# A change to a kernel

A Trainium2 kernel in raw Bass. Each change is traced through the code before it is run; then its result is given, and at the end why.

## The kernel

This version passes the check below. Parts that the changes do not touch are left out, as marked.

~~~python
import math
from contextlib import ExitStack
import numpy as np
import concourse.bass as bass
from concourse import mybir
F32 = mybir.dt.float32
BF16 = mybir.dt.bfloat16
F16 = mybir.dt.float16
I32 = mybir.dt.int32
ALU = mybir.AluOpType
ACT = mybir.ActivationFunctionType
AX = mybir.AxisListType.X
P = 128
MAGIC = 12582912.0
LOW = -1.0e38
PAD_LO = 128.0
LN_EPS = 1e-05
class Sizes:
    def __init__(self, x, dst, Wk, Wa, w_time):
        self.N, self.IN = x.shape
        self.E = dst.shape[0]
# ... lines 22 to 24 left out
        self.H = 4
# ... lines 26 to 29 left out
        self.NO = -(-self.N // P)
        self.LAST = self.N - (self.NO - 1) * P
        used = (self.N + self.T * (P - 1)) // P
        self.NBT = -(-used // (2 * self.B)) * 2
        self.NTT = self.NBT * self.B
        self.CN = self.N // P
        self.CE = self.E // P
        self.REST = self.E - self.CE * P
        self.SG = 16
        self.LN = self.SG // 2
        self.CT = -(-(self.CE + (self.REST > 0)) // (2 * self.SG)) * 2 * self.SG
# ... lines 41 to 46 stand in the diff
        self.NT2 = self.NB * 32
        self.VW = self.PROJ + 2 * self.TD
        self.FREE = self.NT - self.E // P
        self.KW = self.PROJ + self.TD
        self.TW = self.KW + self.DK + self.PROJ
        self.REC = 8
        self.ONE, self.OWN, self.LO, self.SRC, self.SLOT = 3, 4, 5, 6, 7
# ... lines 54 to 56 left out
        self.NOW = 3
        self.LATER = self.G - self.NOW
# ... lines 59 to 63 left out
    def link(ins):
        n[0] += 1
        ins.then_inc(sem, 1)
        eng.wait_ge(sem, base + n[0])
# ... lines 68 to 78 left out
    def pb(self, name, shape=(P, 512), dt=F32):
        return self.ctx.enter_context(self.nc.psum_tensor(f"{self.tag}_{name}", list(shape), dt))
# ... lines 81 to 122 left out
def group_nodes(nc, k, S, ntype, slots, w, *params):
    T, NO, CN, NTT, N = S.T, S.NO, S.CN, S.NTT, S.N
# ... lines 125 to 127 left out
    with ExitStack() as ctx:
# ... lines 129 to 136 left out
        st = s.sb("st", [P, 6, T])
        sti = s.sb("sti", [P, T], I32)
# ... lines 139 to 166 left out
        def _(pool):
            last_slot = nc.gpsimd.to_reg(P * NTT - 1)
# ... lines 169 to 175 left out
            for c in range(NO):
                nc.gpsimd.indirect_dma_start(slots, bass.IndirectOffsetOnAxis(addr[:, c:c + 1], 0), ids[:, c:c + 1], None,
                                             bounds_check=last_slot, oob_is_err=False).then_inc(s_scat, 16)
# ... lines 179 to 189 left out
        def _(dve):
# ... lines 191 to 195 left out
            link(nc.vector.tensor_scalar(inval[:], ty[:], float(T), float(1 << 20), ALU.is_ge, ALU.mult))
# ... lines 197 to 203 left out
            link(nc.vector.tensor_copy(st[:, 0, :], place[:, :, NO - 1]))
            link(nc.vector.tensor_tensor(place[:], place[:], col[:], ALU.subtract))
            link(nc.vector.tensor_tensor(st[:, 1, :], st[:, 0, :], place[:, :, 0], ALU.subtract))
# ... lines 207 to 241 left out
def project(nc, k, S, x, w, table, joint):
    H, DK, PROJ, T, KC, B, NBT, N, IN = S.H, S.DK, S.PROJ, S.T, S.KC, S.B, S.NBT, S.N, S.IN
    TAIL = PROJ - (H - 1) * DK
    WN, QO = S.TW, S.KW
    RB = 4
    RK = 3
    with ExitStack() as ctx:
# ... lines 249 to 255 left out
        s_wq, s_clr, s_xT, s_xTc, s_p, s_kv, s_turn, s_dve, s_x = [
            s.sem(n) for n in ("wq", "clr", "xT", "xTc", "p", "kv", "turn", "dve", "x")]
        s_g = [s.sem(f"g{h}") for h in range(RB)]
        s_sc = [s.sem(f"sc{h}") for h in range(RK)]
        block = ctx.enter_context(nc.Block())
        @block.sync
        def _(sp):
            sp.dma_start(joint[:, S.OUT:], x).then_inc(s_x, 16)
            for h in range(RK):
                sp.wait_ge(s_sc[h], 16 * B * ((NBT + RK - 1 - h) // RK))
            sp.wait_ge(s_x, 16)
        @block.gpsimd
        def _(pool):
            last_node = nc.gpsimd.to_reg(N - 1)
            def gathers(n):
                if n >= RB:
                    pool.wait_ge(s_xT, 2 * (n - RB + 1))
                    pool.sem_inc(s_turn, 1)
# ... lines 274 to 280 left out
            pool.sem_inc(s_turn, 1)
            for n in range(RB - 1):
                gathers(n)
            for n in range(NBT):
                if n + RB - 1 < NBT:
                    gathers(n + RB - 1)
                for j in range(B):
                    pool.wait_ge(s_kv, n * B + j + 1)
                    pool.sem_inc(s_turn, 1)
                    nc.gpsimd.indirect_dma_start(table, bass.IndirectOffsetOnAxis(k.nodes[:, n * B + j:n * B + j + 1], 0), kv[n % RK][:, j, :], None,
                                                 bounds_check=last_node, oob_is_err=False).then_inc(s_sc[n % RK], 16)
        @block.tensor
        def _(pe):
# ... lines 294 to 305 left out
            for n in range(NBT):
# ... lines 307 to 309 left out
                for j in range(B):
# ... lines 311 to 314 left out
                    for c in range(KC):
                        last = nc.tensor.matmul(pP[j][:, 0:WN], xT[n % 2][:, j, c * P:(c + 1) * P],
                                                W[:].rearrange("p c t n -> p c (t n)")[:, c, bass.ds(types[j] * WN, WN)],
# ... lines 318 to 328 left out
        def _(dve):
            link, _ = chain(dve, s_dve)
            dve.wait_ge(s_w, 16 * (3 * KC + 3))
            for to, of in ((W, Wqr), (bias, bqr)):
# ... lines 333 to 340 left out
                if to is W:
# ... lines 342 to 344 left out
            for n in range(NBT):
                types = tile_types(nc, k, S, nc.vector, n)
                if n >= RK:
                    dve.wait_ge(s_sc[n % RK], 16 * B * (n // RK))
                for j in range(B):
                    dve.wait_ge(s_p, n * B + j + 1)
                    nc.vector.tensor_tensor(kv[n % RK][:, j, :], pP[j][:, 0:WN], flat[:, bass.ds(types[j] * WN, WN)], ALU.add).then_inc(s_kv, 1)
def one_hots(nc, S, k, oh_lo, oh_hi, piece, ramp_hi, par, col):
    for d in range(2):
        nc.vector.tensor_tensor(oh_lo[:, par, d], bc(piece[:, d, 0, bass.ds(col, S.SG)], 1, P), k.ramp16[:], ALU.is_equal)
        last = nc.vector.tensor_tensor(oh_hi[:, par, d], bc(piece[:, d, 1, bass.ds(col, S.SG)], 1, S.NO), ramp_hi[:], ALU.is_equal)
    return last
def sort_edges(nc, k, S, src, dst, edge_attr, recs, otile1, bys):
    CT, SG, NO = S.CT, S.SG, S.NO
    with ExitStack() as ctx:
# ... lines 360 to 373 left out
        place_edges(nc, k, S, recs, bys, tails, own, piece, inval, ln, ramp_hi, oh_lo, oh_hi, tri, sel, block4, base)
def count_owners(nc, k, S, src, dst, edge_attr, recs, otile1, tails, own, piece, inval, ln, ramp_hi, oh_lo, oh_hi, tri, sel, block4, base):
    CT, CE, REST, SG, NO, NT = S.CT, S.CE, S.REST, S.SG, S.NO, S.NT
# ... lines 377 to 380 left out
    with ExitStack() as ctx:
# ... lines 382 to 388 left out
        st = s.sb("st", [P, 5, NO])
        sti = s.sb("sti", [P, NO], I32)
# ... lines 391 to 397 left out
        s_in, s_ea, s_dve, s_c, s_oh, s_h, s_hc, s_o, s_oc, s_ot, s_rec, s_pad, s_prep = [
            s.sem(n) for n in ("in", "ea", "dve", "c", "oh", "h", "hc", "o", "oc", "ot", "rec", "pad", "prep")]
        block = ctx.enter_context(nc.Block())
        @block.sync
        def _(sp):
            sp.wait_ge(s_c, 1)
            for d, a in enumerate((dst, src)):
                sp.dma_start(raw[:, d, 0:CE], a[0:CE * P].rearrange("(p c) -> p c", p=P)).then_inc(s_in, 16)
                if REST:
                    sp.dma_start(raw[0:REST, d, CE:CE + 1], a[CE * P:].unsqueeze(1)).then_inc(s_in, 16)
            sp.wait_ge(s_c, 2)
            sp.dma_start(ea[:, 0:CE, :], edge_attr[0:CE * P, :].rearrange("(p c) f -> p c f", p=P)).then_inc(s_ea, 16)
            if REST:
                sp.dma_start(ea[0:REST, CE, :], edge_attr[CE * P:, :]).then_inc(s_ea, 16)
# ... lines 412 to 420 left out
        def _(act):
            act.wait_ge(s_ea, 32 if REST else 16)
# ... lines 423 to 440 left out
        def _(dve):
# ... lines 442 to 448 left out
            nc.vector.memset(padrec[:, :, S.LO:S.LO + 1], PAD_LO)
            nc.vector.memset(padrec[:, :, S.SLOT:S.SLOT + 1].bitcast(I32), 1 << 24).then_inc(s_rec, 1)
            link(nc.vector.tensor_scalar(st[:, 0, :], k.ramp[:, 0:NO], float(P), None, ALU.mult))
            link(nc.vector.tensor_copy(ramp_hi[:], bc(st[:, 0, :], 2, SG)))
            dve.wait_ge(s_in, 64 if REST else 32)
# ... lines 454 to 457 left out
            link(nc.vector.tensor_scalar(inval[:], own[:, 0, :], 100.0 * P, float(1 << 20), ALU.is_ge, ALU.mult))
            with dve.Fori(0, NG // 2) as i:
                for par in range(2):
                    dve.wait_ge(s_h, 2 * i + par)
                    one_hots(nc, S, k, oh_lo, oh_hi, piece, ramp_hi, par, (2 * i + par) * SG).then_inc(s_oh, 1)
            dve.wait_ge(s_h, NG + 1)
            for d in range(2):
                last = nc.vector.tensor_copy(hs[:, d].rearrange("p l o -> p (l o)"), pH[d][:, 0:LN * NO])
            link(last)
            nc.vector.tensor_reduce(tot[:], hs[:].rearrange("p d l o -> p d o l"), op=ALU.add, axis=AX).then_inc(s_hc, 1)
# ... lines 468 to 476 stand in the diff
                                                    op0=ALU.mult, op1=ALU.add))
                for n in range(1, LN):
                    link(nc.vector.tensor_tensor(base[:, d, n, :], base[:, d, n - 1, :], hs[:, d, n - 1, :], ALU.add))
                link(nc.vector.tensor_tensor(junk[:], st[:, 3, :], k.ident[:, 0:NO], ALU.mult))
                link(nc.vector.tensor_reduce(stc[:, d:d + 1], junk[:], op=ALU.add, axis=AX))
                dve.wait_ge(s_prep, 1)
                nc.vector.tensor_scalar(ge[:], ramp_ti[:], stc[0:NO, d:d + 1], None, ALU.is_ge).then_inc(s_oc, 1)
                if d:
                    link(nc.vector.tensor_scalar(tails[:], st[0:1, 2, :], -2.0, 0.0, ALU.add, ALU.max))
# ... lines 486 to 491 left out
        def _(pe):
# ... lines 493 to 495 left out
            with pe.Fori(0, NG // 2) as i:
# ... lines 497 to 512 left out
def place_edges(nc, k, S, recs, bys, tails, own, piece, inval, ln, ramp_hi, oh_lo, oh_hi, tri, sel, block4, base):
    CT, SG, NO, NT, REC, LN = S.CT, S.SG, S.NO, S.NT, S.REC, S.LN
# ... lines 515 to 517 left out
    with ExitStack() as ctx:
# ... lines 519 to 539 left out
        s_stage, s_oh, s_rowp, s_rows, s_tps, s_tlo, s_l, s_selr, s_addr, s_link, s_turn, s_rec, s_whole = [
            s.sem(n) for n in ("stage", "oh", "rowp", "rows", "tps", "tlo", "l", "selr", "addr", "link", "turn", "rec", "whole")]
# ... lines 542 to 547 left out
        def _(sp):
            rows_of = bys.rearrange("(p c) f -> p c f", p=P)
            sp.wait_ge(s_none, 2)
            sp.dma_start(rows_of[:, NT - S.FREE:NT, :], bc(none[:], 1, S.FREE)).then_inc(s_clear, 16)
            for o in range(0, NO, 7):
                n = min(7, NO - o)
                _, at = nc.values_load_multi_w_load_instructions(
                    tails[0:1, o:o + n], engines=[nc.sync.engine], min_val=0, max_val=NT - 2,
                    skip_runtime_bounds_check_because="an owner's last tiles")
                for i, c in enumerate(at):
                    sp.wait_ge(s_clear, 16 * (o + i + 1))
                    sp.dma_start(rows_of[:, bass.ds(c, 2), :], bc(none[:], 1, 2)).then_inc(s_clear, 16)
            sp.wait_ge(s_clear, 16 * (NO + 1))
        @block.scalar
        def _(act):
            def stage(g, par):
                nc.scalar.activation(own_g[:, par], own[:, :, bass.ds(g * SG, SG)], ACT.Copy)
                nc.scalar.activation(piece_g[:, par, 0:4 * SG].rearrange("p (d a t) -> p d a t", d=2, a=2), piece[:, :, :, bass.ds(g * SG, SG)], ACT.Copy).then_inc(s_stage, 1)
# ... lines 566 to 578 left out
            def body(g, par, i, more):
# ... lines 580 to 583 left out
                nc.scalar.activation(rec[:, par, :, 0:3], ln[:, bass.ds(g * SG, SG), :], ACT.Copy)
                nc.scalar.activation(rec[:, par, :, S.OWN], own[:, 0, bass.ds(g * SG, SG)], ACT.Copy)
                nc.scalar.activation(rec[:, par, :, S.LO], piece[:, 0, 0, bass.ds(g * SG, SG)], ACT.Copy)
                nc.scalar.activation(rec[:, par, :, S.SRC], own[:, 1, bass.ds(g * SG, SG)], ACT.Copy).then_inc(s_rec, 1)
# ... lines 588 to 647 left out
        def _(dve):
# ... lines 649 to 654 left out
            PER = 5
            def owner_rows(g, par):
                dve.wait_ge(s_rowp, g + 1)
                nc.vector.tensor_tensor(rows[:, par], bc(pR[0:64, 0, :], 1, 4), block4[:], ALU.mult).then_inc(s_rows, 1)
            def low_parts(d, n):
                dve.wait_ge(s_cur[d], n + 1)
                nc.vector.scalar_tensor_tensor(out=cur[:, d, 1, :], in0=pC[d][:, 0:LO], scalar=0.25, in1=cur[:, d, 0, :],
                                               op0=ALU.mult, op1=ALU.subtract).then_inc(s_low[d], 1)
# ... lines 663 to 666 left out
            def body(g, par, i, more):
                link, n_link = chain(dve, s_link, g * PER)
                for u in range(U):
                    d, half, n = u % 2, u // 2, U * g + u
                    for b in range(2):
                        dve.wait_ge(s_b[b], n + 1)
                        for t in range(4):
                            c = half * LN + 4 * b + t
                            last = nc.vector.scalar_tensor_tensor(
                                out=junk[:, b, t, :], in0=pB[b][:, t, :], scalar=own_g[:, par, d, c:c + 1], in1=tri[:],
                                op0=ALU.is_equal, op1=ALU.mult, accum_out=below[:, par, d, c:c + 1])
# ... lines 678 to 684 left out
                    nc.vector.tensor_tensor(prod[:, u % 2], pL[u % 2][:, 0:LO].rearrange("p (t o) -> p t o", t=LN),
                                            oh_hi[:, par, d, :, half * LN:(half + 1) * LN].rearrange("p o t -> p t o"),
                                            ALU.mult).then_inc(s_selr, 1)
# ... lines 688 to 692 left out
                link(nc.vector.scalar_tensor_tensor(out=slot_i[:], in0=found[:, par], scalar=4.0, in1=below[:, par], op0=ALU.mult, op1=ALU.add))
                nc.vector.tensor_scalar(slot_l[:], slot_i[:], P - 1, None, ALU.bitwise_and)
                link(nc.vector.tensor_scalar(slot_i[:], slot_i[:], 7, None, ALU.logical_shift_right))
                link(nc.vector.scalar_tensor_tensor(out=slot[:], in0=slot_l[:], scalar=float(NT), in1=slot_i[:], op0=ALU.mult, op1=ALU.add))
                dve.wait_ge(s_scat[par], i * (16 * SG))
                link(nc.vector.tensor_tensor(addr[:, par], slot[:], bc(inval[:, bass.ds(g * SG, SG)], 1, 2), ALU.add))
                nc.vector.tensor_copy(rec[:, par, :, S.SLOT].bitcast(I32), addr[:, par, 1, :]).then_inc(s_addr, 1)
                assert n_link[0] == PER, n_link
            in_turns(dve, NG, body)
        @block.gpsimd
        def _(pool):
            last_slot = nc.gpsimd.to_reg(P * NT - 1)
            def body(g, par, i, more):
                pool.wait_ge(s_rec, g + 1)
                pool.wait_ge(s_addr, g + 2)
                pool.sem_inc(s_turn, 1)
                for t in range(SG):
                    nc.gpsimd.indirect_dma_start(recs, bass.IndirectOffsetOnAxis(addr[:, par, 0, t:t + 1], 0),
                                                 rec[:, par, t, :], None, bounds_check=last_slot,
# ... lines 712 to 715 left out
def angle_table(nc, k, S, s, w_time, b_time, blk):
    G, TD, REC = S.G, S.TD, S.REC
# ... lines 718 to 734 left out
    def _(dve):
        link, _ = chain(dve, s_dve)
        link(nc.vector.memset(blk[:], 0.0))
        dve.wait_ge(s_w, 32)
        link(nc.vector.tensor_scalar(wb[:, 0:2 * TD], wb[:, 0:2 * TD], 1.0 / (2 * math.pi), None, ALU.mult))
        nc.vector.tensor_scalar(bq[:].rearrange("p (a b) -> p a b", a=3), bc(wb[:, TD:2 * TD], 1, 3), 0.25, None, ALU.add).then_inc(s_blk, 1)
def ring(j, size):
    return j % size
def turn_of(i, j, size, period):
# ... lines 744 to 750 stand in the diff
    QT = DK - TD
    F3 = 3 * TD
    HG = G // 2
    XT = HG * F3
    RW = TD + S.TW + TD
    RQ = TD + S.KW
    R = 3
    PER = 12
    TAIL = NS - NS // PER * PER
    NOW = S.NOW
    assert TAIL >= 4
    with ExitStack() as ctx:
# ... lines 763 to 767 left out
        row = [s.sb(f"row{n}", [P, G, RW]) for n in range(R)]
        kc = [s.sb(f"kc{n}", [P, G, DK + KE]) for n in range(2)]
        pb = [s.sb(f"pb{n}", [P, G, RC]) for n in range(R)]
# ... lines 771 to 774 left out
        oh = s.sb("oh", [P, P, G], BF16)
# ... lines 776 to 782 left out
        pU = [pX[:, 0:XT].rearrange("p (t f) -> p t f", f=F3), s.pb("pU", [P, HG, F3])[:]]
        (s_tab, s_oh, s_ot, s_otc, s_gat, s_ev, s_own, s_att, s_dve, s_sco, s_clr, s_turn, s_lob, s_of, s_lt, s_ltc, s_sin, s_sinv, s_q) = [
            s.sem(n) for n in ("tab", "oh", "ot", "otc", "gat", "ev", "own", "att", "dve", "sco", "clr", "turn", "lob", "of",
                               "lt", "ltc", "sin", "sinv", "q")]
        s_u, s_tu, s_fr, s_as = [[s.sem(f"{n}{h}") for h in range(2)] for n in ("u", "tu", "fr", "as")]
        s_row, s_v, s_mid, s_fwd = [[s.sem(f"{n}{h}") for h in range(R)] for n in ("row", "v", "mid", "fwd")]
# ... lines 789 to 792 left out
        def rounds(eng, step):
            with eng.Fori(0, NS // PER) as i:
                for j in range(PER):
                    step(PER * i + j, i, j, 4)
            for j in range(TAIL):
                step(NS - TAIL + j, NS // PER, j, TAIL - 1 - j)
        @block.sync
        def _(sp):
            def records(n, j):
                q = ring(j, 4)
                sp.dma_start(rec[q][:], recs_v[:, bass.ds(n * G, G), :]).then_inc(s_rec[q], 16)
# ... lines 804 to 811 left out
            def step(n, i, j, left):
                h, q = ring(j, 2), ring(j, R)
                if left >= 4:
                    sp.wait_ge(s_own, n + 1)
                    records(n + 4, j + 4)
                sp.wait_ge(s_sinv, n + 1)
                sp.dma_start(spill[:, bass.ds(n * G, G), :], row[q][:, :, 0:2 * TD + PROJ]).then_inc(s_v[q], 16)
                sp.wait_ge(s_att, n + 1)
                sp.dma_start(runs[:, bass.ds(n * G, G), :], at[h][:]).then_inc(s_as[h], 16)
                sp.wait_ge(s_sco, n + 1)
                sp.dma_start(mid[:, bass.ds(n * G + NOW, S.LATER), :], pb[q][:, NOW:G, :]).then_inc(s_mid[q], 16)
            rounds(sp, step)
            for h in range(2):
                sp.wait_ge(s_as[h], 16 * (NS // 2))
            for q in range(R):
                sp.wait_ge(s_v[q], 16 * (-(-(NS - q) // R)))
                sp.wait_ge(s_mid[q], 16 * (-(-(NS - q) // R)))
        @block.gpsimd
        def _(pool):
            last_slot = nc.gpsimd.to_reg(P * S.NT - 1)
            def gathers(n, i, j):
                q = ring(j, R)
                pool.wait_ge(s_of, n + 1)
                pool.wait_ge(s_v[q], 16 * turn_of(i, j, R, PER))
                pool.sem_inc(s_turn, 1)
                for t in range(G):
                    nc.gpsimd.indirect_dma_start(row[q][:, t, TD:TD + S.TW], None, table,
                                                 bass.IndirectOffsetOnAxis(of[q][:, t:t + 1], 0)).then_inc(s_row[q], 16)
            def scatters(n, q):
                pool.wait_ge(s_sco, n + 1)
                pool.sem_inc(s_turn, 1)
                for t in range(NOW):
                    forward(nc, S, pb[q], t, bys, last_slot).then_inc(s_fwd[q], 16)
            def step(n, i, j, left):
                if left >= 2:
                    pool.wait_ge(s_sco, n)
                    gathers(n + 2, i, j + 2)
                scatters(n, ring(j, R))
            gathers(0, 0, 0)
            gathers(1, 0, 1)
            rounds(pool, step)
            for q in range(R):
                pool.wait_ge(s_fwd[q], 16 * NOW * (-(-(NS - q) // R)))
        @block.scalar
        def _(act):
            def lows(n, i, j):
                q = ring(j, 4)
                act.wait_ge(s_rec[q], 16 * (turn_of(i, j, 4, PER) + 1))
                act.wait_ge(s_oh, n - 1 if not isinstance(n, int) else max(n - 1, 0))
                nc.scalar.activation(lob[ring(j, 2)][:], rec[q][:, :, S.LO], ACT.Copy).then_inc(s_lob, 1)
            def sources(n, i, j):
                q = ring(j, R)
                act.wait_ge(s_row[q], 16 * G * turn_of(i, j, R, PER))
                nc.scalar.activation(of[q][:], rec[ring(j, 4)][:, :, S.SRC], ACT.Copy).then_inc(s_of, 1)
            def owners(n, i, j):
                h, q, r = ring(j, 2), ring(j, 4), ring(j, R)
                act.wait_ge(s_mid[r], 16 * turn_of(i, j, R, PER))
                act.wait_ge(s_fwd[r], 16 * NOW * turn_of(i, j, R, PER))
                act.wait_ge(s_as[h], 16 * turn_of(i, j, 2, PER))
# ... lines 871 to 873 left out
            def whole_turns(n):
                act.wait_ge(s_sinv, n)
                for u in range(2):
                    act.wait_ge(s_u[u], n + 1)
                    act.wait_ge(s_fr[u], n)
                    nc.scalar.activation(frac[:, u * HG:(u + 1) * HG, :], pU[u], ACT.Copy, bias=MAGIC).then_inc(s_tu[u], 1)
# ... lines 880 to 897 left out
            def cosines(n, i, j):
                h, q = ring(j, 2), ring(j, R)
                r = row[q]
# ... lines 901 to 903 left out
                act.wait_ge(s_row[q], 16 * G * (turn_of(i, j, R, PER) + 1))
# ... lines 905 to 907 left out
            def step(n, i, j, left):
                if left >= 1:
                    whole_turns(n + 1)
                    owners(n + 1, i, j + 1)
                    gathered(n + 1, j + 1)
                if left >= 3:
                    lows(n + 3, i, j + 3)
                    sources(n + 3, i, j + 3)
                if left >= 2:
                    transposed(n + 2, j + 2)
                if left >= 1:
                    cosines(n + 1, i, j + 1)
                    queries(n + 1, j + 1)
# ... lines 921 to 934 left out
        def _(pe):
            def transposes(n, i, j):
# ... lines 937 to 939 left out
                pe.wait_ge(s_rec[q], 16 * (turn_of(i, j, 4, PER) + 1))
# ... lines 941 to 951 left out
            def gathers(n, j):
                _, tiles = nc.values_load_multi_w_load_instructions(
# ... lines 954 to 964 left out
            def step(n, i, j, left):
                if left >= 1:
                    angles(n + 1)
                    gathers(n + 1, j + 1)
                if left >= 2:
                    transposes(n + 2, i, j + 2)
# ... lines 971 to 977 left out
        def _(dve):
# ... lines 979 to 981 left out
            def own_one_hots(n, j):
# ... lines 983 to 985 left out
                nc.vector.tensor_tensor(oh[:], bc(lob[h][:], 1, P), k.ramp16[:, :, 0:G], ALU.is_equal).then_inc(s_oh, 1)
            def parts_of_turns(n):
                dve.wait_ge(s_sinv, n)
                for u in range(2):
                    dve.wait_ge(s_tu[u], n + 1)
                    part = frac[:, u * HG:(u + 1) * HG, :]
                    nc.vector.scalar_tensor_tensor(out=part, in0=part, scalar=MAGIC, in1=pU[u],
                                                   op0=ALU.subtract, op1=ALU.subtract).then_inc(s_fr[u], 1)
            def step(n, i, j, left):
                h, q = ring(j, 2), ring(j, R)
                link, n_link = chain(dve, s_dve, n * 3)
                if left >= 2:
                    own_one_hots(n + 2, j + 2)
                if left >= 1:
                    parts_of_turns(n + 1)
                c = kc[h]
                rq = row[q][:, :, RQ:RQ + DK]
                re = row[q][:, :, RW - TD:RW]
                rk = row[q][:, :, RQ + DK:RW].rearrange("p t (h f) -> p t h f", h=H)
                ck = c[:, :, DK:DK + KE].rearrange("p t (h f) -> p t h f", h=H)
                dve.wait_ge(s_sin, n + 1)
                dve.wait_ge(s_own, n + 1)
                dve.wait_ge(s_ev, (n + 1) * G)
                nc.vector.tensor_copy(pQ[1][:, :, 0:QT], rq[:, :, 0:QT])
                nc.vector.tensor_tensor(pQ[1][:, :, QT:DK], rq[:, :, QT:DK], re, ALU.add)
                dve.wait_ge(s_q, n + 1)
                link(nc.vector.tensor_tensor(pQ[0][:, :, QT:DK], pQ[0][:, :, QT:DK], c[:, :, DK + PROJ:DK + KE], ALU.add))
                link(nc.vector.tensor_tensor(rk, rk, bc(pQ[0][:], 2, H), ALU.mult))
                nc.vector.tensor_reduce(at[h][:, :, 0:H], rk, op=ALU.add, axis=AX).then_inc(s_att, 1)
                link(nc.vector.tensor_tensor(ck, ck, bc(pQ[1][:], 2, H), ALU.mult))
                nc.vector.tensor_reduce(pb[q][:, :, S.SC:S.SC + H], ck, op=ALU.add, axis=AX).then_inc(s_sco, 1)
                assert n_link[0] == 3
# ... lines 1018 to 1020 left out
            rounds(dve, step)
def forward(nc, S, pb, t, bys, last_slot):
    return nc.gpsimd.indirect_dma_start(bys, bass.IndirectOffsetOnAxis(pb[:, t, S.SLOTC:S.SLOTC + 1].bitcast(I32), 0), pb[:, t, :], None,
                                        bounds_check=last_slot, oob_is_err=False)
def softmax(nc, k, S, d, att_d, keys, alpha_d, mid=None, bys=None):
    TP, SPn, H, NT2 = S.TP, S.SP, S.H, S.NT2
    C = TP * P
    SCALE = 1.0 / math.sqrt(S.DK)
    with ExitStack() as ctx:
# ... lines 1030 to 1033 left out
        key = s.sb("key", [SPn, C + 2])
# ... lines 1035 to 1043 left out
        pF = s.pb("pF")
        s_in, s_a, s_dve, s_sub, s_exp, s_c, s_t, s_e, s_f, s_k, s_x = [
            s.sem(n) for n in ("in", "a", "dve", "sub", "exp", "c", "t", "e", "f", "k", "x")]
        if bys is not None:
            s_turn = s.sem("turn")
            pb = [s.sb(f"pb{n}", [P, S.LATER, S.RC]) for n in range(8)]
            s_pb, s_sc = [[s.sem(f"{n}{j}") for j in range(8)] for n in ("pb", "sc")]
# ... lines 1051 to 1054 left out
        def _(sp):
            kv = keys.rearrange("t e -> (t e)")
            sp.wait_ge(s_k, 1)
            sp.dma_start(key[:, 1:C + 1], kv[0:SPn * C].rearrange("(p c) -> p c", p=SPn)).then_inc(s_in, 16)
            if SPn > 1:
                with nc.allow_non_contiguous_dma(reason="one word of each partition"):
                    sp.dma_start(key[1:SPn, 0:1], kv[0:SPn * C].rearrange("(p c) -> p c", p=SPn)[0:SPn - 1, C - 1:C]).then_inc(s_in, 16)
                    sp.dma_start(key[0:SPn - 1, C + 1:C + 2], kv[0:SPn * C].rearrange("(p c) -> p c", p=SPn)[1:SPn, 0:1]).then_inc(s_in, 16)
# ... lines 1063 to 1077 left out
        def _(pe):
# ... lines 1079 to 1081 left out
            for n in range(2):
# ... lines 1083 to 1086 left out
                nc.tensor.transpose(pF[0:SPn, 0:H], src, k.ident[0:H, 0:H]).then_inc(s_f, 1)
        @block.gpsimd
        def _(pool):
            if bys is not None:
                last_slot = nc.gpsimd.to_reg(P * S.NT - 1)
                for n in range(S.AHEAD):
                    pool.wait_ge(s_pb[n % 8], 16 * (n // 8 + 1))
                    pool.sem_inc(s_turn, 1)
                    for t in range(S.LATER):
                        forward(nc, S, pb[n % 8], t, bys, last_slot).then_inc(s_sc[n % 8], 16)
                for n in range(8):
                    pool.wait_ge(s_sc[n], 16 * S.LATER * (S.AHEAD // 8))
        @block.scalar
        def _(act):
            if bys is not None:
                for n in range(S.AHEAD):
                    if n >= 8:
                        act.wait_ge(s_sc[n % 8], 16 * S.LATER * (n // 8))
                    nc.scalar.dma_start(pb[n % 8][:], mid[:, n * S.G + S.NOW:(n + 1) * S.G, :]).then_inc(s_pb[n % 8], 16)
# ... lines 1106 to 1109 left out
        def _(dve):
            link, _ = chain(dve, s_dve)
            link(nc.vector.memset(zero[:], 0.0))
            link(nc.vector.memset(key[:, 0:1], -2.0))
            nc.vector.memset(key[:, C + 1:C + 2], -2.0).then_inc(s_k, 1)
            dve.wait_ge(s_in, 16 * NIN)
            link(nc.vector.tensor_tensor(run[:], key[:, 1:C + 2], key[:, 0:C + 1], ALU.is_equal))
            link(nc.vector.tensor_scalar(low[:], run[:, 0:C], -LOW, LOW, ALU.mult, ALU.add))
            link(nc.vector.tensor_scalar(stop[:], run[:, 1:C + 1], -1.0, 1.0, ALU.mult, ALU.add))
# ... lines 1119 to 1124 left out
            def scans(n, back, data0, src, dst, form, first, op0, op1):
# ... lines 1126 to 1136 left out
                link(nc.vector.tensor_copy(cin[:], pF[0:SPn, 0:H]))
# ... lines 1138 to 1140 left out
            def last_of_run(n):
                for h in range(H):
                    last = nc.vector.tensor_tensor(m[:, h, :], m[:, h, :], stop[:], ALU.mult)
                link(last)
                scans(n, True, run[:, 1:C + 1], m, v, 1, 0.0, ALU.mult, ALU.add)
            scans(0, False, low[:], a, m, 0, LOW, ALU.add, ALU.max)
            last_of_run(1)
# ... lines 1148 to 1158 stand in the diff
    pK = [s.pb(f"pK{n}", [P, 4, P]) for n in range(2)]
    s_r, s_dve, s_sp, s_key, s_t, s_c, s_kt, s_kc, s_o = [s.sem(n) for n in ("r", "dve", "sp", "key", "t", "c", "kt", "kc", "o")]
    block = s.ctx.enter_context(nc.Block())
    loads = [list(range(b, min(b + 4, NB))) for b in range(0, NB, 4)]
    keyed = [list(range(b, min(b + 4, NK))) for b in range(0, NK, 4)]
    def width(n):
        return min(P, NB * 32 - n * P)
# ... lines 1166 to 1172 stand in the diff
                sp.dma_start(keys[b * P:b * P + width(b), :], keyT[0:width(b), b, :]).then_inc(s_o, 16)
        v = att_d.rearrange("(b t) h e -> (t h) b e", t=32)
        for n, bs in enumerate(loads):
            sp.wait_ge(s_c, n + 1)
            sp.dma_start(v[:, bs[0]:bs[0] + len(bs), :], attT[:, bs[0]:bs[0] + len(bs), :]).then_inc(s_o, 16)
        sp.wait_ge(s_o, 16 * (NK + len(loads)))
    @block.vector
    def _(dve):
        if load is not None:
            dve.wait_ge(s_r, 16)
# ... lines 1183 to 1195 stand in the diff
        for n, bs in enumerate(keyed):
            if n >= 2:
                pe.wait_ge(s_kc, n - 1)
            for j, b in enumerate(bs):
                last = nc.tensor.transpose(pK[n % 2][0:width(b), j, :], key[:, b * P:b * P + width(b)], k.ident[:])
            last.then_inc(s_kt, 1)
        pe.wait_ge(s_sp, 1)
        for n, bs in enumerate(loads):
            if n >= 2:
                pe.wait_ge(s_c, n - 1)
            for j, b in enumerate(bs):
                last = nc.tensor.transpose(pA[n % 2][:, j, :], att[:, b * 32:(b + 1) * 32, :].rearrange("p t h -> p (t h)"), k.ident[:])
# ... lines 1208 to 1218 left out
def weights(nc, k, S, d, alpha_d, al, tiles=None, of=None):
    NB, H = S.NB, S.H
    with ExitStack() as ctx2:
        s2 = Scope(nc, ctx2, f"al{d}")
        alT = s2.sb("alT", [P, NB, P])
        s_i, s_t, s_c, s_o = s2.sem("i"), s2.sem("t"), s2.sem("c"), s2.sem("o")
        pA = [s2.pb(f"pA{n}", [P, 4, P]) for n in range(2)]
        block = ctx2.enter_context(nc.Block())
        loads = [list(range(b, min(b + 4, NB))) for b in range(0, NB, 4)]
        @block.sync
        def _(sp):
            sp.dma_start(alT[:], alpha_d.rearrange("(b t) h e -> (t h) b e", t=32)).then_inc(s_i, 16)
            if tiles is not None:
                sp.dma_start(tiles[:], of).then_inc(s_o, 16)
# ... lines 1233 to 1240 left out
                    last = nc.tensor.transpose(pA[n % 2][:, j, :], alT[:, b, :], k.ident[:])
                last.then_inc(s_t, 1)
        @block.scalar
        def _(act):
            for n, bs in enumerate(loads):
                act.wait_ge(s_t, n + 1)
                nc.scalar.activation(al[:, bs[0] * 32:(bs[-1] + 1) * 32, :].rearrange("p t h -> p (t h)"),
# ... lines 1248 to 1256 stand in the diff
    off = s2.sb("off", [P, G, P])
    neg = [s2.sb(f"neg{n}", [P, G]) for n in range(2)]
    den = s2.sb("den", [P, NO, H])
    SETS = 1 if bys is not None else 2
    pS = [s2.pb(f"pS{n}") for n in range(SETS * HG)]
    s_v = [s2.sem(f"v{n}") for n in range(4)]
    s_w, s_p, s_add, s_oh, s_neg, s_off, s_den, s_al, s_x = [s2.sem(n) for n in ("w", "p", "add", "oh", "neg", "off", "den", "al", "x")]
# ... lines 1264 to 1293 stand in the diff
                r = row[j][:, WT:G, head:head + H * DK].rearrange("p t (h f) -> p t h f", h=H)
                nc.gpsimd.tensor_tensor(r, r, bc(al[:, bass.ds(n * G + WT, G - WT), :], 3, DK), ALU.mult).then_inc(s_wp, 1)
            rounds(pool, step)
    @block.sync
    def _(sp):
# ... lines 1299 to 1311 stand in the diff
        else:
            def step(n, j, i, left):
                if left >= 4:
                    sp.wait_ge(s_p, (n + 2) * HG)
                    load(nc.sync, n + 4, j)
            rounds(sp, step)
    @block.tensor
    def _(pe):
        def step(n, j, i, left):
            h = j % 2
            pe.wait_ge(s_oh, n + 1)
            pe.wait_ge(s_w, n + 1)
            pe.wait_ge(s_al, n + 1)
# ... lines 1325 to 1335 stand in the diff
    def _(act):
        def step(n, j, i, left):
            h = j % 2
            nc.scalar.activation(neg[h][:], k.lo[:, bass.ds(n * G, G)], ACT.Copy, scale=-1.0).then_inc(s_neg, 1)
            if bys is not None:
                nc.scalar.activation(pF[j][:], al[:, bass.ds(n * G, G), :], ACT.Copy).then_inc(s_f, 1)
            nc.scalar.activation(row[j][:, :, VW:AW], al[:, bass.ds(n * G, G), :], ACT.Copy).then_inc(s_al, 1)
            act.wait_ge(s_neg, n + 1)
            for t in range(G):
                last = nc.scalar.activation(off[:, t, :], k.ramp[:], ACT.Abs, bias=neg[h][:, t:t + 1])
            last.then_inc(s_off, 1)
            act.wait_ge(s_off, n + 1)
            act.wait_ge(s_p, n * HG)
            if bys is not None and left >= 2:
                load(nc.scalar, n + 2, (j + 2) % 4)
            nc.scalar.activation(oh[h][:], off[:], ACT.Relu, bias=1.0, scale=-1.0).then_inc(s_oh, 1)
        rounds(act, step)
    @block.vector
    def _(dve):
        nc.vector.memset(den[:], 0.0).then_inc(s_p, HG)
        nc.vector.memset(total[:], 0.0).then_inc(s_add, SETS * HG)
        def weigh(n, j, i):
            dve.wait_ge(s_v[j], 16 * (i + 1))
            r = row[j][:, 0:WT, head:head + H * DK].rearrange("p t (h f) -> p t h f", h=H)
            if bys is not None:
                dve.wait_ge(s_f, n + 1)
                factor = pF[j][:]
            else:
                factor = al[:, bass.ds(n * G, WT), :]
            nc.vector.tensor_tensor(r, r, bc(factor, 3, DK), ALU.mult).then_inc(s_w, 1)
        def add(n, j):
            _, tiles = nc.values_load_multi_w_load_instructions(
                k.otile[d][0:1, bass.ds(n * G, G)], engines=[nc.vector.engine], min_val=0, max_val=NO - 1,
                skip_runtime_bounds_check_because="an owner's tile")
# ... lines 1370 to 1376 stand in the diff
                weigh(n + 1, (j + 1) % 4, i + (j == 3))
            add(n, j)
        weigh(0, 0, 0)
        rounds(dve, step)
        dve.wait_ge(s_add, NS * HG + SETS * HG)
        link, _ = chain(dve, s_den)
        sums = total[:].rearrange("p (o f) -> p o f", f=AW)
        link(nc.vector.tensor_scalar(den[:], sums[:, :, VW:AW], 1e-16, None, ALU.add))
        link(nc.vector.reciprocal(den[:], den[:]))
        for h in range(H):
            part = sums[:, :, head + h * DK:head + (h + 1) * DK]
            last = nc.vector.tensor_tensor(part, part, bc(den[:, :, h], 2, DK), ALU.mult)
        if d:
            link(last)
            e0 = 0 if head else H * DK
            old = k.acc0[:].rearrange("p (o f) -> p o f", f=AW)
            for a, b, w in ((head, k.head0, H * DK), (e0, 0 if k.head0 else H * DK, VW - H * DK)):
                nc.vector.tensor_tensor(sums[:, :, a:a + w], sums[:, :, a:a + w], old[:, :, b:b + w], ALU.add)
def store_sums(nc, k, S, total, joint, W, Wa):
    OUT, NO, N, OC = S.OUT, S.NO, S.N, S.OC
    AW = S.VW + S.H
    t = total[:].rearrange("p (o f) -> p o f", f=AW)
# ... lines 1399 to 1420 left out
def output(nc, k, S, W, joint, ba, gamma, beta, out):
    T, OUT, IN, B, NBT, N, OC = S.T, S.OUT, S.IN, S.B, S.NBT, S.N, S.OC
    RB = 4
    with ExitStack() as ctx:
# ... lines 1425 to 1427 left out
        row = [s.sb(f"row{n}", [P, B, OUT + IN]) for n in range(RB)]
# ... lines 1429 to 1434 left out
        total = s.sb("total", [P, 2, B])
# ... lines 1436 to 1442 left out
        s_par, s_b, s_clr, s_aT, s_aTc, s_p, s_y, s_z, s_link, s_m1, s_m2, s_q1, s_q2, s_var, s_root, s_turn = [
            s.sem(n) for n in ("par", "b", "clr", "aT", "aTc", "p", "y", "z", "link", "m1", "m2", "q1", "q2", "var", "root", "turn")]
        s_g = [s.sem(f"g{n}") for n in range(RB)]
        s_sc = [s.sem(f"sc{h}") for h in range(2)]
        block = ctx.enter_context(nc.Block())
        @block.sync
        def _(sp):
# ... lines 1450 to 1452 left out
            for h in range(2):
                sp.wait_ge(s_sc[h], 16 * B * ((NBT + 1 - h) // 2))
        @block.gpsimd
        def _(pool):
            last_node = nc.gpsimd.to_reg(N - 1)
            def gathers(n):
                if n >= RB:
                    pool.wait_ge(s_z, n - RB + 1)
                    pool.sem_inc(s_turn, 1)
                for j in range(B):
                    nc.gpsimd.indirect_dma_start(row[n % RB][:, j, :], None, joint,
                                                 bass.IndirectOffsetOnAxis(k.nodes[:, n * B + j:n * B + j + 1], 0),
                                                 bounds_check=last_node, oob_is_err=False).then_inc(s_g[n % RB], 16)
            for r in row:
                nc.gpsimd.memset(r[:], 0.0).then_inc(s_clr, 1)
            pool.wait_ge(s_clr, RB)
            pool.sem_inc(s_turn, 1)
            for n in range(RB - 1):
                gathers(n)
            for n in range(NBT):
# ... lines 1473 to 1475 left out
                pool.sem_inc(s_turn, 1)
                for j in range(B):
                    nc.gpsimd.indirect_dma_start(out, bass.IndirectOffsetOnAxis(k.nodes[:, n * B + j:n * B + j + 1], 0), z[n % 2][:, j, :], None,
                                                 bounds_check=last_node, oob_is_err=False).then_inc(s_sc[n % 2], 16)
        @block.tensor
        def _(pe):
            flat = bias[:].rearrange("p t n -> p (t n)")
            def transposes(n):
# ... lines 1484 to 1487 left out
                for j in range(B):
                    for c in range(OC):
                        last = nc.tensor.transpose(pT[h][j // 2][:, j % 2, c * P:(c + 1) * P], row[n % RB][:, j, c * P:(c + 1) * P], k.ident[:])
# ... lines 1491 to 1494 left out
            for n in range(NBT):
# ... lines 1496 to 1501 left out
                for j in range(B):
                    if j % 2 == 0:
                        pe.wait_ge(s_aTc, 2 * n + j // 2 + 1)
                    for c in range(OC):
                        nc.tensor.matmul(pP[h][j // 2][:, j % 2, :], aT[h][:, j, c * P:(c + 1) * P],
                                         W.rearrange("p c t n -> p c (t n)")[:, c, bass.ds(types[j] * IN, IN)],
                                         start=(c == 0), stop=False)
                    nc.tensor.matmul(pP[h][j // 2][:, j % 2, :], k.ones[0:1, :], flat[:, bass.ds(types[j] * IN, IN)],
# ... lines 1510 to 1537 left out
        def _(dve):
# ... lines 1539 to 1542 left out
            for m in range(NBT + 1):
                n = m - 1
                if n >= 0:
                    nc.vector.tensor_scalar(mean[:, 1, :], total[:, 1, :], -1.0 / IN, None, ALU.mult).then_inc(s_m2, 1)
                if m < NBT:
# ... lines 1548 to 1555 left out
                    nc.vector.tensor_scalar(mean[:, 0, :], total[:, 0, :], -1.0 / IN, None, ALU.mult).then_inc(s_m1, 1)
# ... lines 1557 to 1568 left out
                nc.vector.tensor_scalar(var[:], dev[:], 1.0 / IN, LN_EPS, ALU.mult, ALU.add).then_inc(s_var, 1)
                dve.wait_ge(s_root, m + 1)
                link(nc.vector.reciprocal(inv[:], root[:]))
                if n >= 0:
                    if n >= 2:
                        dve.wait_ge(s_sc[n % 2], 16 * B * (n // 2))
# ... lines 1575 to 1585 left out
def gnn_resnorm(nc, x, src, dst, edge_attr_5, node_type_19, Wk, bk, Wq, bq, Wv, bv, Wa, ba, gamma, beta, w_time, b_time, out):
    Scope.held = []
    S = Sizes(x, dst, Wk, Wa, w_time)
# ... lines 1589 to 1593 left out
    mid = nc.dram_tensor("mid", [P, S.NT, S.RC], F32, kind="Internal").ap()
    bys = nc.dram_tensor("bys", [P * S.NT, S.RC], F32, kind="Internal").ap()
# ... lines 1596 to 1598 left out
    att = [nc.dram_tensor(f"att{d}", [S.NT2, S.H, P], F32, kind="Internal").ap() for d in range(2)]
    alpha = [nc.dram_tensor(f"alpha{d}", [S.NT2, S.H, P], F32, kind="Internal").ap() for d in range(2)]
    with ExitStack() as ctx:
# ... lines 1602 to 1623 left out
        with ExitStack() as ctx2:
            s2 = Scope(nc, ctx2, "edge")
# ... lines 1626 to 1630 left out
            AW = S.VW + S.H
            k.lo = s2.sb("lo", [P, S.NT], BF16)
            k.head0 = S.TD
            bys_v = bys.rearrange("(p c) f -> p c f", p=P)
            with ExitStack() as ctx3:
                crd = Scope(nc, ctx3, "runs0").sb("crd", [P, S.NT, S.H + 1])
# ... lines 1637 to 1640 left out
            with ExitStack() as ctx3:
                crd = Scope(nc, ctx3, "runs1").sb("crd", [P, S.NT, S.H + 1])
# ... lines 1643 to 1681 left out
~~~

## The check

Each version is built for the chip and then run in the instruction-level simulator with its race detector on. The run must end, and the outputs must be finite and agree with the reference within bounds. A version can fail by a data race, a semaphore race, a deadlock, NaN or inf, wrong values, a read of memory that it has not written, or a refusal by the build. The simulator fills memory that was never written with NaN and refuses most reads of bytes that still belong to an earlier tile.

## Change 1, to the kernel above

~~~diff
--- before.py
+++ after.py
@@ -41,6 +41,7 @@
         used = (self.E + self.NO * (2 * P - 1)) // (2 * P) * 2
         self.G = 8
         self.NT = -(-used // (2 * self.G)) * 2 * self.G
+        self.NT0 = -(-((self.E + self.NO * (P - 1)) // P) // (2 * self.G)) * 2 * self.G
         self.TP = -(-used // P)
         self.SP = -(-used // self.TP)
         self.NB = -(-max(self.NT, self.SP * self.TP) // 32)
@@ -468,9 +469,9 @@
             for d in range(2):
                 dve.wait_ge(s_o, d + 1)
                 link(nc.vector.tensor_copy(st[:, 4, :], pO[1][:, 0:NO]))
-                link(nc.vector.tensor_scalar(sti[:], st[:, 4, :], float(2 * P - 1), None, ALU.add))
-                link(nc.vector.tensor_scalar(sti[:], sti[:], 8, None, ALU.logical_shift_right))
-                link(nc.vector.tensor_scalar(st[:, 1, :], sti[:], 2.0, None, ALU.mult))
+                link(nc.vector.tensor_scalar(sti[:], st[:, 4, :], float((1 + d) * P - 1), None, ALU.add))
+                link(nc.vector.tensor_scalar(sti[:], sti[:], 7 + d, None, ALU.logical_shift_right))
+                link(nc.vector.tensor_scalar(st[:, 1, :], sti[:], float(1 + d), None, ALU.mult))
                 link(nc.vector.tensor_tensor_scan(st[:, 2, :], st[:, 1, :], zero[:, 0:NO], 0.0, ALU.add, ALU.add))
                 link(nc.vector.tensor_tensor(st[:, 3, :], st[:, 2, :], st[:, 1, :], ALU.subtract))
                 link(nc.vector.scalar_tensor_tensor(out=base[:, d, 0, :], in0=st[:, 3, :], scalar=float(P), in1=pO[0][:, 0:NO],
@@ -744,7 +745,7 @@
     return (period // size) * i + j // size
 def exchange(nc, k, S, w_time, b_time, table, recs, spill, mid, runs, bys):
     NT, G, DK, PROJ, TD, H, NO, N, RC, REC = S.NT, S.G, S.DK, S.PROJ, S.TD, S.H, S.NO, S.N, S.RC, S.REC
-    NS = NT // G
+    NS = S.NT0 // G
     GW = 2 * PROJ + DK
     KE = PROJ + TD
     VK = 2 * PROJ
@@ -1148,11 +1149,12 @@
             for h in range(H):
                 nc.vector.tensor_tensor(a[:, h, :], a[:, h, :], v[:, h, :], ALU.subtract).then_inc(s_sub, 1)
 def to_runs(nc, k, S, s, d, crd, keys, att_d, load=None):
-    NT, H, NB = S.NT, S.H, S.NB
+    NT, H, NB = S.NT if d else S.NT0, S.H, S.NB
     NK = -(-NB * 32 // P)
     att = s.sb("att", [P, NB * 32, H])
     key = s.sb("key", [P, NB * 32])
     lo_i = s.sb("lo_i", [P, NT], I32)
+    lo = k.lo[:, 0:NT]
     keyT = s.sb("keyT", [P, NK, P])
     attT = s.sb("attT", [P, NB, P])
     pA = [s.pb(f"pA{n}", [P, 4, P]) for n in range(2)]
@@ -1166,7 +1168,7 @@
     @block.sync
     def _(sp):
         if load is not None:
-            sp.dma_start(crd[:], load).then_inc(s_r, 16)
+            sp.dma_start(crd[:, 0:NT, :], load[:, 0:NT, :]).then_inc(s_r, 16)
         for n, bs in enumerate(keyed):
             sp.wait_ge(s_kc, n + 1)
             for b in bs:
@@ -1183,13 +1185,13 @@
         if NB * 32 > NT:
             nc.vector.memset(key[:, NT:NB * 32], -1.0)
             nc.vector.memset(att[:, NT:NB * 32, :], 0.0)
-        nc.vector.tensor_copy(key[:, 0:NT], crd[:, :, H]).then_inc(s_key, 1)
-        nc.vector.tensor_copy(att[:, 0:NT, :], crd[:, :, 0:H]).then_inc(s_sp, 1)
+        nc.vector.tensor_copy(key[:, 0:NT], crd[:, 0:NT, H]).then_inc(s_key, 1)
+        nc.vector.tensor_copy(att[:, 0:NT, :], crd[:, 0:NT, 0:H]).then_inc(s_sp, 1)
         link, _ = chain(dve, s_dve)
-        link(nc.vector.tensor_copy(lo_i[:], crd[:, :, H]))
+        link(nc.vector.tensor_copy(lo_i[:], crd[:, 0:NT, H]))
         link(nc.vector.tensor_scalar(lo_i[:], lo_i[:], P - 1, None, ALU.bitwise_and))
-        link(nc.vector.tensor_scalar(k.lo[:], crd[:, :, H], 0.0, PAD_LO, ALU.is_lt, ALU.mult))
-        nc.vector.tensor_tensor(k.lo[:], k.lo[:], lo_i[:], ALU.add)
+        link(nc.vector.tensor_scalar(lo, crd[:, 0:NT, H], 0.0, PAD_LO, ALU.is_lt, ALU.mult))
+        nc.vector.tensor_tensor(lo, lo, lo_i[:], ALU.add)
     @block.tensor
     def _(pe):
         pe.wait_ge(s_key, 1)
@@ -1248,9 +1250,10 @@
                                      pA[n % 2][:, 0:len(bs), :].rearrange("p b e -> p (b e)"), ACT.Copy).then_inc(s_c, 1)
 def aggregate(nc, k, S, s2, d, rows_v, head, al, total, crd=None, mid=None, bys=None):
     NT, G, DK, H, VW, NO = S.NT, S.G, S.DK, S.H, S.VW, S.NO
-    NS = NT // G
+    NS = (NT if d else S.NT0) // G
     AW = VW + H
-    HG = G // 2
+    PER = 2 if d else 1
+    HG = G // PER
     row = [s2.sb(f"row{n}", [P, G, AW]) for n in range(4)]
     WT = G if bys is not None else G - 2
     oh = [s2.sb(f"oh{n}", [P, G, P]) for n in range(2)]
@@ -1264,30 +1267,36 @@
     s_wp = s2.sem("wp")
     block = s2.ctx.enter_context(nc.Block())
     SKIP = S.AHEAD if bys is not None else 0
+    ROUNDS, REST = (NS - SKIP) // 4, (NS - SKIP) % 4
     if bys is not None:
         pb = [s2.sb(f"pb{n}", [P, S.LATER, S.RC]) for n in range(4)]
         s_pb, s_sc = [[s2.sem(f"{n}{j}") for j in range(4)] for n in ("pb", "sc")]
         s_turn = s2.sem("turn")
         s_f = s2.sem("f")
-        pF = [s2.pb(f"pF{n}", [P, G, H]) for n in range(4)]
+        pF = [pS[n][:, 320:320 + G * H].rearrange("p (t h) -> p t h", h=H) for n in range(4)]
     def rounds(eng, step):
         with eng.Fori(0, NS // 4 - 1) as i:
             for j in range(4):
                 step(4 * i + j, j, i, 4)
-        for j in range(4):
-            step(NS - 4 + j, j, NS // 4 - 1, 3 - j)
+        last = 4 + NS % 4
+        for j in range(last):
+            step(NS - last + j, j % 4, NS // 4 - 1 + j // 4, last - 1 - j)
     def load(eng, n, j):
         eng.dma_start(row[j][:, :, 0:VW], rows_v[:, bass.ds(n * G, G), 0:VW]).then_inc(s_v[j], 16)
     @block.gpsimd
     def _(pool):
         if bys is not None:
             last_slot = nc.gpsimd.to_reg(P * S.NT - 1)
-            with pool.Fori(0, (NS - SKIP) // 4) as i:
+            def send(j, i):
+                pool.wait_ge(s_pb[j], 16 * (i + 1))
+                pool.sem_inc(s_turn, 1)
+                for t in range(S.LATER):
+                    forward(nc, S, pb[j], t, bys, last_slot).then_inc(s_sc[j], 16)
+            with pool.Fori(0, ROUNDS) as i:
                 for j in range(4):
-                    pool.wait_ge(s_pb[j], 16 * (i + 1))
-                    pool.sem_inc(s_turn, 1)
-                    for t in range(S.LATER):
-                        forward(nc, S, pb[j], t, bys, last_slot).then_inc(s_sc[j], 16)
+                    send(j, i)
+            for j in range(REST):
+                send(j, ROUNDS)
         else:
             def step(n, j, i, left):
                 pool.wait_ge(s_v[j], 16 * (i + 1))
@@ -1299,13 +1308,17 @@
         for n in range(2 if bys is not None else 4):
             load(nc.sync, n, n)
         if bys is not None:
-            with sp.Fori(0, (NS - SKIP) // 4) as i:
+            def fetch(n, j, i):
+                sp.wait_ge(s_sc[j], 16 * S.LATER * i)
+                sp.dma_start(pb[j][:], mid[:, bass.ds((n + SKIP) * G + S.NOW, S.LATER), :]).then_inc(s_pb[j], 16)
+            with sp.Fori(0, ROUNDS) as i:
                 for j in range(4):
-                    sp.wait_ge(s_sc[j], 16 * S.LATER * i)
-                    sp.dma_start(pb[j][:], mid[:, bass.ds((4 * i + j + SKIP) * G + S.NOW, S.LATER), :]).then_inc(s_pb[j], 16)
+                    fetch(4 * i + j, j, i)
+            for j in range(REST):
+                fetch(4 * ROUNDS + j, j, ROUNDS)
             v = bys.rearrange("(p c) f -> p c f", p=P)
             for j in range(4):
-                sp.wait_ge(s_sc[j], 16 * S.LATER * ((NS - SKIP) // 4))
+                sp.wait_ge(s_sc[j], 16 * S.LATER * (ROUNDS + (j < REST)))
             for a in range(0, NT, NT // 8):
                 sp.dma_start(crd[:, a:a + NT // 8, :], v[:, a:a + NT // 8, S.SC:S.SC + H + 1]).then_inc(s_x, 16)
             sp.wait_ge(s_x, 16 * 8)
@@ -1325,11 +1338,11 @@
             if bys is None:
                 pe.wait_ge(s_wp, n + 1)
             for t in range(G):
-                if t % 2 == 0:
-                    pe.wait_ge(s_add, n * HG + t // 2 + 1)
-                last = nc.tensor.matmul(pS[j % SETS * HG + t // 2][:, 0:AW], oh[h][:, t, :], row[j][:, t, :],
-                                        start=(t % 2 == 0), stop=(t % 2 == 1))
-                if t % 2:
+                if t % PER == 0:
+                    pe.wait_ge(s_add, n * HG + t // PER + 1)
+                last = nc.tensor.matmul(pS[j % SETS * HG + t // PER][:, 0:AW], oh[h][:, t, :], row[j][:, t, :],
+                                        start=(t % PER == 0), stop=(t % PER == PER - 1))
+                if t % PER == PER - 1:
                     last.then_inc(s_p, 1)
         rounds(pe, step)
     @block.scalar
@@ -1370,7 +1383,7 @@
             for q in range(HG):
                 dve.wait_ge(s_p, (n + 1) * HG + q + 1)
                 dve.wait_ge(s_add, n * HG + SETS * HG + q)
-                o = total[:, bass.ds(tiles[2 * q] * AW, AW)]
+                o = total[:, bass.ds(tiles[PER * q] * AW, AW)]
                 nc.vector.tensor_tensor(o, o, pS[j % SETS * HG + q][:, 0:AW], ALU.add).then_inc(s_add, 1)
         def step(n, j, i, left):
             if left >= 1:
~~~

### Trace

**Step 1. The hunks.**
- Sizes: adds `NT0`, owner padding to 128 rather than 256, rounded to 16 tiles.
- count_owners: `sti`, `st[:,1]` take 127/shift 7/×1 for d=0 and 255/shift 8/×2 for d=1.
- exchange: `NS = S.NT0 // G`.
- to_runs: NT is NT0 for d=0; slices of `crd`, `load`, `k.lo`.
- aggregate sizes: NS from NT0 for d=0, `PER` 1 or 2, `HG` 8 or 4.
- aggregate: `ROUNDS`/`REST`; `pF` moves into columns 320 onward of `pS[0..3]`; tail of `4 + NS % 4` steps.
- gpsimd and sync: `send`, `fetch`, with leftovers.
- PE and DVE: one matmul group per `PER` tiles; `tiles[PER * q]`.

**Step 2. Is NT0 large enough?** The sum over owners of ceil(c/128) is at most (E + 127·NO)/128, the floor used. An owner with 129 edges: 129+127=256, >>7 gives 2, ×1 gives 2. For d=1: 129+255=384, >>8 gives 1, ×2 gives 2. Both shifts act on the I32 `sti`, as before. `tails` is formed under `if d:`, so bys keeps pairs. The sort places records by `st[:,3]`·P, so odd tile starts cause no overlap.

**Step 3. exchange.** NS is even, since NT0 is a multiple of 16. `s_as[h]` expects 16·(NS//2), which holds. `assert TAIL >= 4` depends on drawn sizes not printed. PE's owner gathers are partly left out, but `s_ev` counts G per step, eight per step. `mid`, `spill` and `runs` get groups 0..NS-1.

**Step 4. to_runs, d=0.** Are unwritten bytes read? `crd[:, 0:NT, :]` is loaded, and every read is now cut to 0:NT. `key[:, NT:NB*32]` and the matching `att` part are memset to -1 and 0. `k.lo` past NT0 stays unwritten, but aggregate d=0 reads `bass.ds(n * G, G)` with n < NT0/8 only; d=1 rewrites all of it. Closed.

**Step 5. Tail of rounds.** Take NS=22: Fori runs 4 trips, n=0..15; last=6, so n=16..21, j%4 = 0,1,2,3,0,1, i = 4,4,4,4,5,5. Slot is n%4 and turn is n//4 throughout. `weigh(n+1, ..., i + (j == 3))` at n=19 gives i=5, right for n=20. ACT loads n+2 while left ≥ 2: the last is at n=19, for 21. For NS%4=0 the old form returns.

**Step 6. Leftovers of mid.** With NS-SKIP=4a+2, fetches 4a and 4a+1 use slots 0 and 1, wait for `16 * LATER * a`, and raise s_pb to 16(a+1), the value `send(j, ROUNDS)` waits for. SP's final wait is ROUNDS+1 for j<2. The counts match, before the `crd` reads.

**Step 7. Semaphores with HG=8.** Initially s_p=8, s_add=8. PE at n, t waits s_add ≥ 8n+t+1: at n=0 met by the memset; at n=1, t=0 needs 9, the add from bank 0 of step 0. DVE waits s_p ≥ 8(n+1)+q+1, so bank q is complete. It waits s_add ≥ 8n+8+q, so adds into one owner's `o` are serial. ACT at n waits s_p ≥ 8n, meaning PE has finished steps up to n-2; then load n+2 may take row slot (n-2)%4. At the last n the adds total 8NS+8, the final wait. No cycle appears.

**Step 8. Space and columns.** PSUM: SETS·HG is 1·8 = 8 banks for d=0 and 2·4 = 8 for d=1; previously 4+4. Does AW reach column 320? `TW` = 2·PROJ+TD+DK goes into one 512-column bank in project, and XT = 12·TD fits pX, so TD ≤ 42. With PROJ about 4·DK, PROJ is at most about 208, and AW about 296. The bytes of pF (320..351 with G·H=32) are therefore apart from the sums. A start=True matmul clears bits over the bank, not the data, so pF survives.

**Step 9. Bank use by pF.** Bytes are apart, but is the bank? The Trainium skill's PSUM page says that two different engines on one bank × quadrant at once collide even on disjoint columns, reads included. All accesses here cover 128 partitions.

ACT step 1, after the Relu of step 0 raises s_oh to 1: neg, then `pF[1]` into bank 1. ACT's last s_p wait was ≥ 0. PE step 0 starts on that same s_oh=1 (with s_w, s_al) and writes bank 1 at t=1, waiting only for s_add ≥ 2, already 8. Neither waits for the other.

**Step 10. The DVE side.** DVE step n runs `weigh(n + 1)`, reading `pF[(n+1)%4]`, before `add(n)`. Its waits are s_v and `s_f, n + 2`. For n=0 it reads bank 1 while PE step 0 writes bank 1 with t=1. For a middle trip n=6, weigh(7) reads bank 3; PE step 6 writes bank 3 after s_add ≥ 52, which add(5) satisfies, earlier in DVE order. So again PE's write and DVE's read are unordered. The weigh streams G·H·DK elements, long against one matmul, so overlap is also likely in time.

**Step 11. ACT against add.** ACT's pF write for n+1 in bank (n+1)%4 has no wait on add(n-1), which reads the same bank. Same-byte reuse of pF[j] is safe: ACT at n+3 waits for PE step n+1, which needed weigh(n+1), after weigh(n).

**Step 12. Weighing.** Counts, coverage and tail arithmetic close. What remains is the shared bank: PE, ACT and DVE touch pS[0..3] without order from the first aggregate steps. Before the change pF had its own tiles. The forecast is a PSUM bank conflict; a detector that judges only bytes would let the version through, since the columns are disjoint.

Verdict before the run: it fails with a data race (chance of passing: 46 in 100).

### Result

The version failed with a data race.

~~~text
PsumBankConflict: PSUM bank conflict (core 0): PE WRITE(sum0_pS1) and the earlier DVE READ(sum0_pS1) both use PSUM bank 1, partitions 0-31, and nothing orders them: the earlier instruction is DVE instruction #8046 and engine PE is only synchronized with DVE instructions through #8045.
Prior Instruction I-12981 : DVE TensorTensor wait:S[sum0_f]>=R[DVE_tmp_12978] out=[dt.float32@sum0_row1_set+32:[[2080, 128], [260, 8], [1, 224]]] in=[dt.float32@sum0_row1_set+32:[[2080, 128], [260, 8], [1, 224]], dt.float32@sum0_pS1_set+320:[[512, 128], [1, 32], [0, 56]]] op=AluOpType.mult  update:S[sum0_w]++1
Current Instruction I-12454 :  PE Matmult wait:S[sum0_add]>=R[PE_tmp_12451] out=[dt.float32@sum0_pS1_set:[[512, 128], [1, 260]]] in=[dt.float32@sum0_row0_set+260:[[2080, 128], [1, 260]], dt.float32@sum0_oh0_set+128:[[1024, 128], [1, 128]]] start_tensor_calc=True stop_tensor_calc=True tile_size=(128, 128) tile_position=(0, 0)  update:S[sum0_p]++1
~~~

## Trying a fix

Step 10 found it: `sum0_pS1` is `pS[1]`, whose column 320 DVE #8046 reads as `pF[1]`, while PE writes columns 0-259 of bank 1. All eight banks hold sums, so the factors must leave PSUM. Reading `al` directly also removes ACT's copy (steps 9, 11), without more SBUF.

~~~diff
--- before.py
+++ after.py
@@ -1273,6 +1273,4 @@
         s_pb, s_sc = [[s2.sem(f"{n}{j}") for j in range(4)] for n in ("pb", "sc")]
         s_turn = s2.sem("turn")
-        s_f = s2.sem("f")
-        pF = [pS[n][:, 320:320 + G * H].rearrange("p (t h) -> p t h", h=H) for n in range(4)]
     def rounds(eng, step):
         with eng.Fori(0, NS // 4 - 1) as i:
@@ -1351,6 +1349,4 @@
             h = j % 2
             nc.scalar.activation(neg[h][:], k.lo[:, bass.ds(n * G, G)], ACT.Copy, scale=-1.0).then_inc(s_neg, 1)
-            if bys is not None:
-                nc.scalar.activation(pF[j][:], al[:, bass.ds(n * G, G), :], ACT.Copy).then_inc(s_f, 1)
             nc.scalar.activation(row[j][:, :, VW:AW], al[:, bass.ds(n * G, G), :], ACT.Copy).then_inc(s_al, 1)
             act.wait_ge(s_neg, n + 1)
@@ -1371,9 +1367,5 @@
             dve.wait_ge(s_v[j], 16 * (i + 1))
             r = row[j][:, 0:WT, head:head + H * DK].rearrange("p t (h f) -> p t h f", h=H)
-            if bys is not None:
-                dve.wait_ge(s_f, n + 1)
-                factor = pF[j][:]
-            else:
-                factor = al[:, bass.ds(n * G, WT), :]
+            factor = al[:, bass.ds(n * G, WT), :]
             nc.vector.tensor_tensor(r, r, bc(factor, 3, DK), ALU.mult).then_inc(s_w, 1)
         def add(n, j):
~~~

Only PE sums and DVE adds then touch pS, and `s_p` and `s_add` order them bank by bank. `al` is already finished before this block, and the second direction reads it the same way; WT equals G here. Dropping `s_f` leaves the row order on `s_v`, `s_w` and `s_p`. The remaining risk is a fault later in the run, such as the leftover `mid` groups or the second direction's tail, that the conflict hid. Chance of passing: 85 in 100.

The patched version passed the check.

The run confirms the repair in the simulator; the patched version was not run on a chip. It cures the fault: no pF remains in the banks of pS, and with it go ACT's unordered writes there. It gives up the factor copy in PSUM, so `weigh` now reads both inputs from SBUF, but keeps NT0 and the eight sum banks. The try's "must leave PSUM" is too strong: waits that order every conflicting pair of accesses to a shared bank would also meet the rule. That `al` is finished before this block rests on a left-out call. No printed place shows the same slip.

## Why change 1 failed

The deciding rule is in the message and on the Trainium skill's PSUM page: two engines must be ordered per bank and quadrant, disjoint columns included. Before the change `pF` had its own `s2.pb` tiles, so no sum shared a bank with it. By that page a chip raises `PSUM_COLLISION`, and colliding reads mostly return wrong data, so overlap there is harmful (not run).

The trace in hindsight. The forecast was right. Step 10 decided it, with the exact pair reported: `weigh(1)` reading bank 1 against PE step 0 at t=1. Its middle trip recounts: add(5), q=3 brings `s_add` to 8+40+4=52.

Step 8's "With PROJ about 4·DK" is loose. The message gives DK=56 and AW=260, and its offset 32 is likely TD, so PROJ is likely 192 against 224. The conclusion that the columns are apart stands.

The result settles step 12's doubt about "a detector that judges only bytes": this one judges banks. The patched version has none of them, since it has no `pF`. Step 3 rested partly on left-out lines.

To carry over. When a PSUM tile is moved into spare columns of another tile's bank, check that any two accesses by different engines to that bank in the same 32-partition quadrant are ordered by waits, because disjoint columns do not separate them.
